# A change to a kernel

A Trainium2 kernel in raw Bass. Each change is traced through the code before it is run; then its result is given, and at the end why.

## The inputs

From the reference program:

~~~python
kernel_name = 'mk_early_fusion_d4_tok_img1024_r4_436ead'
~~~

The reference program's inputs, by name, type and shape:

~~~text
x: float32 [4, 1, 512, 256]
txt: float32 [4, 32, 256]
L0_tok_W_qkv: float32 [256, 768]
L0_tok_b_qkv: float32 [768]
L0_tok_W_out: float32 [256, 256]
L0_tok_b_out: float32 [256]
L0_tok_ln_gamma: float32 [256]
L0_tok_ln_beta: float32 [256]
L0_attn_Wqkv: float32 [768, 256]
L0_attn_Wout: float32 [256, 256]
L0_attn_alpha: float32 [16, 8]
L0_attn_beta: float32 [16, 8]
L0_ffn_t_emb: float32 [4, 256]
L0_ffn_sw1: float32 [256, 512]
L0_ffn_sb1: float32 [512]
L0_ffn_sw3: float32 [256, 512]
L0_ffn_sb3: float32 [512]
L0_ffn_sw2: float32 [512, 256]
L0_ffn_sb2: float32 [256]
L0_ffn_w1: float32 [8, 256, 256]
L0_ffn_b1: float32 [8, 256]
L0_ffn_w2: float32 [8, 256, 256]
L0_ffn_b2: float32 [8, 256]
L1_attn_Wq: float32 [256, 256]
L1_attn_Wk: float32 [256, 256]
L1_attn_Wv: float32 [256, 256]
L1_attn_Wo: float32 [256, 256]
L1_ffn_enc_w: float32 [256, 512]
L1_ffn_enc_b: float32 [512]
L1_ffn_s2c_w: float32 [512, 64]
L1_ffn_s2c_b: float32 [64]
L1_ffn_r_w1: float32 [64, 64]
L1_ffn_r_b1: float32 [64]
L1_ffn_r_w2: float32 [64, 8]
L1_ffn_r_b2: float32 [8]
L1_ffn_e_w1: float32 [8, 64, 256]
L1_ffn_e_b1: float32 [8, 256]
L1_ffn_e_w2: float32 [8, 256, 64]
L1_ffn_e_b2: float32 [8, 64]
L1_ffn_c2s_w: float32 [64, 512]
L1_ffn_c2s_b: float32 [512]
L1_ffn_dec_w: float32 [512, 256]
L1_ffn_dec_b: float32 [256]
L1_ffn_ln_g: float32 [256]
L1_ffn_ln_b: float32 [256]
L2_attn_Wq: float32 [256, 1024]
L2_attn_Wk: float32 [256, 1024]
L2_attn_Wv: float32 [256, 1024]
L2_attn_Wr: float32 [1024, 256]
L2_ffn_ln1_g: float32 [256]
L2_ffn_ln1_b: float32 [256]
L2_ffn_Wqkv: float32 [256, 768]
L2_ffn_bqkv: float32 [768]
L2_ffn_Wo: float32 [256, 256]
L2_ffn_bo: float32 [256]
L2_ffn_ln2_g: float32 [256]
L2_ffn_ln2_b: float32 [256]
L2_ffn_gate_w: float32 [256, 8]
L2_ffn_W1: float32 [8, 256, 1024]
L2_ffn_b1: float32 [8, 1024]
L2_ffn_W2: float32 [8, 1024, 256]
L2_ffn_b2: float32 [8, 256]
L2_ffn_rW1: float32 [256, 1024]
L2_ffn_rb1: float32 [1024]
L2_ffn_rW2: float32 [1024, 256]
L2_ffn_rb2: float32 [256]
L2_ffn_coef_w: float32 [256, 2]
L2_ffn_coef_b: float32 [2]
L3_attn_ln_g: float32 [256]
L3_attn_ln_b: float32 [256]
L3_attn_w_qkv: float32 [768, 256]
L3_attn_b_qkv: float32 [768]
L3_attn_w_ent: float32 [1, 256]
L3_attn_b_ent: float32 [1]
L3_attn_w_out: float32 [256, 256]
L3_attn_b_out: float32 [256]
L3_ffn_w12: float32 [8, 1024, 256]
L3_ffn_w3: float32 [8, 256, 512]
L3_ffn_gate_w: float32 [8, 256]
~~~

## The kernel

This version passes the check below. Parts that the changes do not touch are left out, as marked.

~~~python
import concourse.bass as bass
from concourse import mybir
from contextlib import ExitStack, contextmanager
F32 = mybir.dt.float32
BF16 = mybir.dt.bfloat16
F32R = mybir.dt.float32r
ALU = mybir.AluOpType
ACT = mybir.ActivationFunctionType
AX = mybir.AxisListType
P = 128
B = 4
S_IMG, S_TXT = 512, 32
T = S_IMG + S_TXT
D = 256
KC = D // P
# ... lines 16 to 18 left out
E = 8
# ... lines 20 to 40 left out
STACKS = {"k": (K_PARTS, PART_ROWS), "q": (Q_PARTS, P), "b": (BIAS_PARTS, P)}
# ... lines 42 to 54 left out
def stage(nc, label):
    numbers = []
    with ExitStack() as scope:
        def sb(name, shape, dt):
            return scope.enter_context(nc.sbuf_tensor(f"{label}_{name}", shape, dt))
        def sem(name):
            s = scope.enter_context(nc.semaphore(f"{label}_{name}"))
            numbers.append(s.num)
            return s
# ... lines 64 to 66 left out
class Chain:
    def __init__(self, eng, sem):
        self.eng, self.sem, self.n = eng, sem, 0
    def __call__(self, ins):
        self.n += 1
        ins.then_inc(self.sem, 1)
        self.eng.wait_ge(self.sem, self.n)
def layer_norm(nc, env, label, src, dst, n, eps, gamma=None, beta=None, add_to=None,
               prefetch=()):
# ... lines 76 to 78 left out
    with stage(nc, label) as (block, sb, sem):
# ... lines 80 to 83 left out
        if prefetch:
            @block.sync
            def _(sp):
                for to, of in prefetch:
                    sp.dma_start(to, of).then_inc(prefetched, 16)
                sp.wait_ge(prefetched, 16 * len(prefetch))
# ... lines 90 to 105 left out
        def _(act):
            act.preload_act_table_set("natural_log_exp_and_others")
            for i, (a, b) in enumerate(pieces):
                act.wait_ge(centered, i + 1)
                act.activation(square[:, :, a:b], dst[:, :, a:b], ACT.Square).then_inc(squared, 1)
# ... lines 111 to 140 left out
def attention_order(wide, poly, bias, heads, nch, parts):
# ... lines 142 to 156 left out
        before = None
# ... lines 158 to 173 left out
    else:
        sides = "kqb" if bias else "kq"
        steps += [("dense", side, 0) for side in sides]
        first = ahead(0)
# ... lines 178 to 180 left out
        before, norm = None, None
# ... lines 182 to 209 left out
def attention(nc, env, label, x, n, wqkv, out, causal=False, poly=False, bias=False, wide=False,
# ... lines 211 to 220 left out
    cut = 256 if causal and not wide else n // 2
# ... lines 222 to 239 left out
    with stage(nc, label) as (block, sb, sem):
        sides = () if wide else ("kqb" if bias else "kq")
        high = {s: sb(f"high_{s}", [P, KC, n], F32R) for s in sides}
        low = {s: sb(f"low_{s}", [P, KC, n], F32R) for s in sides}
# ... lines 244 to 260 left out
        pool_step, dve_step = sem("pool_step"), sem("dve_step")
# ... lines 262 to 277 left out
        def mask_into(pe, use, pieces, t, mask):
            lo = toks[t][1]
            first = toks[t][0] + lo
# ... lines 281 to 287 left out
        if prefetch:
            @block.sync
            def _(sp):
                for dst, src in prefetch:
                    sp.dma_start(dst, src).then_inc(prefetched, 16)
                sp.wait_ge(prefetched, 16 * len(prefetch))
        @block.tensor
        def _(pe):
            for step in steps:
# ... lines 297 to 311 left out
                elif kind == "value":
                    _, t, w, _ = step
                    a = toks[t][0]
                    width = 512 if wide else D + (1 if gate else 0)
# ... lines 316 to 429 left out
        def _(act):
            for step in steps:
# ... lines 432 to 444 left out
                elif kind == "stack":
                    _, side, g, h, _ = step
                    if wide:
# ... lines 448 to 450 left out
                        dst, done = (kst, k_high) if side == "k" else (qst, q_high)
                        act.activation(two(dst[g % 2][:, h, :]), both(use, 0, P, n // 2), ACT.Copy).then_inc(done, 1)
# ... lines 453 to 457 left out
                elif kind == "prob":
# ... lines 459 to 466 left out
                    dst = prob[lo:P, (block_no % 2) * heads + h, :]
# ... lines 468 to 479 left out
                elif kind == "ocopy":
# ... lines 481 to 499 left out
                    if cut * 2 == n:
                        act.activation(two(osum[:, g % 2, :]), ps[:, k:k + 2, 0:cut], ACT.Copy).then_inc(sums_copied, 1)
# ... lines 502 to 505 left out
                elif kind == "mrow":
# ... lines 507 to 510 left out
                    src = ps[:, b0:b0 + k, :].bitcast(BF16)
                    act.activation(qst2[g % 2][MAX_ROW:MAX_ROW + 3, h:h + k, :],
                                   src[MAX_ROW:MAX_ROW + 3, :, 0:n], ACT.Copy).then_inc(mrows_ready, 1)
# ... lines 514 to 574 left out
        def _(dve):
            chain = Chain(dve, dve_step)
            for no, step in enumerate(steps):
# ... lines 578 to 580 left out
                if kind == "dense":
                    _, side, mc, _ = step
                    dve.wait_ge(high_ready[side], mc + 1)
                    dve.scalar_tensor_tensor(out=two(low[side][:, mc, :]), in0=both(use, 0, P, n // 2),
                                             scalar=vec({"q": bq, "k": bk, "b": "zero"}[side], mc),
                                             in1=two(high[side][:, mc, :].bitcast(F32)), op0=ALU.add,
                                             op1=ALU.subtract).then_inc(low_ready[side], 1)
                elif kind == "value":
# ... lines 589 to 592 left out
                    src = ps[lo:P, bank(use, 0), 0:nh * hd].rearrange("p (h d) -> p h d", h=nh)
                    dst = value[lo:P, t, w * nh:(w + 1) * nh, 0:hd]
# ... lines 595 to 602 left out
                    if gate:
# ... lines 604 to 606 left out
                        dve.tensor_scalar(dst, dst, gates[lo:P, t:t + 1], None, ALU.mult).then_inc(values_ready, 1)
                elif kind == "stack" and wide:
                    _, side, g, h, _ = step
                    if side == "k":
                        dve.wait_ge(k_high, g + 1)
                        dve.tensor_tensor(two(kst2[g % 2][0:hd, h, :]), both(use, 0, hd, n // 2),
                                          two(kst[g % 2][0:hd, h, :].bitcast(F32)), ALU.subtract).then_inc(k_stacked, 1)
                    else:
                        dve.wait_ge(q_high, g + 1)
                        dve.tensor_tensor(two(qst[g % 2][hd:P, h, :]), both(use, hd, P, n // 2),
                                          two(qst[g % 2][hd:P, h, :].bitcast(F32)), ALU.subtract).then_inc(q_stacked, 1)
# ... lines 618 to 645 left out
def out_projection(nc, env, label, o, n, wo, res, dst, bo="zero", factor=None, parts=4):
    ps, vec = env["ps"], env["vec"]
    pieces = [(0, n // 2), (n // 2, n)]
    with stage(nc, label) as (block, sb, sem):
# ... lines 650 to 660 left out
        def _(dve):
            chain = Chain(dve, step)
            for mc in range(KC):
                dve.wait_ge(projected, mc + 1)
                src = ps[:, 2 * mc:2 * mc + 2, 0:n // 2]
# ... lines 666 to 669 left out
                else:
                    chain(dve.tensor_scalar(scaled[:, :, :], src, vec(bo, mc), factor, ALU.add, ALU.mult))
                    chain(dve.tensor_tensor(d, r, scaled[:, :, :], ALU.add))
def hash_ffn(nc, env, label, x, h, w):
    ps, vec = env["ps"], env["vec"]
    fc, n = 4, T
    half, per = n // 2, n // E
    slots = 4
    pieces = [(0, half), (half, n)]
    steps = [(k, f) for f in range(fc) for k in "ab"] + [("c", mc) for mc in range(KC)]
    for e in range(E):
# ... lines 681 to 683 left out
    steps.append(("d", E - 1))
    def mine(t, c, e):
        lo, hi = sorted((3 * e % E, (3 * e + 3) % E))
        return t[:, c, :].rearrange("p (j r) -> p r j", r=E)[:, lo:hi + 1:hi - lo, :]
    with stage(nc, label) as (block, sb, sem):
        w1 = sb("w1", [P, E, KC, D], F32)
        w2 = sb("w2", [P, E, KC, D], F32)
        gated = sb("gated", [P, fc, n], F32)
        silu = sb("silu", [P, fc, n], F32)
        hidden = sb("hidden", [P, 2, KC, 2 * per], F32)
# ... lines 694 to 696 left out
        w1_loaded = [sem(f"w1_loaded{e}") for e in range(E)]
        w2_loaded = [sem(f"w2_loaded{e}") for e in range(E)]
        silu_ready, gated_ready, hidden_ready, step = map(sem, ("silu_ready", "gated_ready", "hidden_ready", "step"))
        @block.sync
        def _(sp):
            for e in range(E):
                sp.dma_start(w1[:, e, :, :], w["f0_w1"][e].rearrange("(c p) n -> p c n", p=P)).then_inc(w1_loaded[e], 16)
                sp.dma_start(w2[:, e, :, :], w["f0_w2"][e].rearrange("(c p) n -> p c n", p=P)).then_inc(w2_loaded[e], 16)
        @block.tensor
        def _(pe):
            for use, (kind, k) in enumerate(steps):
# ... lines 708 to 710 left out
                if kind in "ab":
                    m = w["f0_sw1"] if kind == "a" else w["f0_sw3"]
                    for i, (a, b) in enumerate(pieces):
                        for c in range(KC):
                            mm = pe.matmul(ps[:, 2 * s + i, 0:half], m[:, c, k * P:k * P + P], x[:, c, a:b],
                                           start=(c == 0), stop=(c == KC - 1))
                elif kind == "c":
                    pe.wait_ge(gated_ready, fc)
                    for i, (a, b) in enumerate(pieces):
                        for f in range(fc):
                            mm = pe.matmul(ps[:, 2 * s + i, 0:half], w["f0_sw2"][:, f, k * P:k * P + P],
                                           gated[:, f, a:b], start=(f == 0), stop=(f == fc - 1))
                elif kind == "u":
                    pe.wait_ge(w1_loaded[k], 16)
                    for f in range(KC):
                        for c in range(KC):
                            mm = pe.matmul(ps[:, 2 * s + f, 0:2 * per].rearrange("p (r j) -> p r j", r=2),
                                           w1[:, k, c, f * P:f * P + P], mine(x, c, k),
                                           start=(c == 0), stop=(c == KC - 1))
                else:
                    pe.wait_ge(w2_loaded[k], 16)
                    pe.wait_ge(hidden_ready, k + 1)
                    for mc in range(KC):
                        for f in range(KC):
                            mm = pe.matmul(ps[:, 2 * s + mc, 0:2 * per], w2[:, k, f, mc * P:mc * P + P],
                                           hidden[:, k % 2, f, :], start=(f == 0), stop=(f == KC - 1))
                mm.then_inc(filled[s], 1)
        @block.scalar
        def _(act):
            for use, (kind, k) in enumerate(steps):
                s = use % slots
                if kind == "a":
                    act.wait_ge(filled[s], use // slots + 1)
                    act.activation(silu[:, k, :].rearrange("p (i w) -> p i w", i=2), ps[:, 2 * s:2 * s + 2, 0:half],
                                   ACT.Silu, bias=vec("f0_sb1", k)).then_inc(silu_ready, 1)
                    act.wait_ge(silu_ready, k + 1)
                    act.sem_inc(freed[s], 1)
                elif kind == "u":
# ... lines 749 to 752 left out
                    for f in range(KC):
                        a = act.activation(hidden[:, k % 2, f, :], ps[:, 2 * s + f, 0:2 * per], ACT.Gelu,
# ... lines 755 to 759 left out
        def _(dve):
            chain = Chain(dve, step)
            for use, (kind, k) in enumerate(steps):
                s = use % slots
                src = ps[:, 2 * s:2 * s + 2, 0:half]
                if kind == "b":
                    dve.wait_ge(filled[s], use // slots + 1)
                    dve.wait_ge(silu_ready, k + 1)
                    dve.scalar_tensor_tensor(out=gated[:, k, :].rearrange("p (i w) -> p i w", i=2), in0=src,
# ... lines 769 to 773 left out
                elif kind == "c":
                    dve.wait_ge(filled[s], use // slots + 1)
                    chain(dve.tensor_scalar(tmp[:, :].rearrange("p (i w) -> p i w", i=2), src, vec("f0_sb2", k), 0.5,
# ... lines 777 to 779 left out
                elif kind == "d":
                    dve.wait_ge(filled[s], use // slots + 1)
                    for mc in range(KC):
# ... lines 783 to 787 left out
def dense_layers(nc, env, label, layers):
    ps, vec = env["ps"], env["vec"]
# ... lines 790 to 792 left out
    with stage(nc, label) as (block, sb, sem):
# ... lines 794 to 796 left out
        def _(pe):
            for use, (li, mc) in enumerate(steps):
                src, rows, weight, m, _, _, _, _ = layers[li]
                s = use % slots
                if mc == 0 and use:
                    pe.wait_ge(evacuated, use)
                elif use >= slots:
                    pe.wait_ge(evacuated, use - slots + 1)
                kcs = src.shape[1]
                for i in range(2):
                    for k in range(kcs):
                        mm = pe.matmul(ps[0:m, 2 * s + i, 0:half], weight[0:rows, k, mc * P:mc * P + m],
                                       src[0:rows, k, i * half:(i + 1) * half], start=(k == 0), stop=(k == kcs - 1))
                mm.then_inc(filled[s], 1)
        @block.scalar
        def _(act):
            for use, (li, mc) in enumerate(steps):
                _, _, _, m, _, dst, func, b = layers[li]
                s = use % slots
                act.wait_ge(filled[s], use // slots + 1)
# ... lines 817 to 823 stand in the diff
    slots = 2
    toks = chunks(T)
    nt = len(toks)
    ne = E + (1 if dense_expert else 0)
    xk = x.shape[1]
    rk = route_x.shape[1]
    rw = E + (2 if dense_expert else 0)
# ... lines 831 to 837 stand in the diff
            if e == 0 and f == early:
                steps += [("turn", 0, 0), ("spread", 0, 0)]
            if e and f == 0:
                steps.append(("spread", e, 0))
            steps.append(("up", e, f))
            if gated:
                steps.append(("up2", e, f))
    if early == hidden_chunks:
        at = 1 + early
        steps[at:at] = [("turn", 0, 0), ("spread", 0, 0)]
    routed = steps.index(("spread", 0, 0))
    hid_bufs = 4
    split = xrows == P
    lag = 2 if split else 1
    with stage(nc, label) as (block, sb, sem):
        logits = sb("logits", [P, nt, rw], F32)
        names = ("left", "chosen", "first", "key", "weight", "pick1")
        left, chosen, first, key, weight, pick1 = [sb(k, [P, nt, E], F32) for k in names]
        top1, top2, mk, total, inv = [sb(k, [P, nt, 1], F32) for k in ("top1", "top2", "mk", "total", "inv")]
        cmax, csum, cinv = [sb(k, [P, nt, 1], F32) for k in ("cmax", "csum", "cinv")]
        coef = sb("coef", [P, nt, 2], F32)
# ... lines 859 to 865 stand in the diff
        if split:
            x_parts = [sb(f"x_{k}", [P, xk, T], F32R) for k in ("high", "low")]
            w1_parts = [sb(f"w1_{k}", [P, 2, xk, width], F32R) for k in ("high", "low")]
# ... lines 869 to 875 stand in the diff
        route_loaded, b2_loaded, prefetched = sem("route_loaded"), sem("b2_loaded"), sem("prefetched")
        w1_loaded = [sem(f"w1_loaded{i}") for i in range(2)]
        w2_loaded = [sem(f"w2_loaded{i}") for i in range(2)]
        chain_sem, logits_ready, exp_ready, diff_ready, comb_ready, comb_t_ready = map(
            sem, ("chain", "logits_ready", "exp_ready", "diff_ready", "comb_ready", "comb_t_ready"))
        cleared, spread_ready, act_ready, hidden_ready, expert_up, down_done, acc_ready, out_step = map(
# ... lines 882 to 896 stand in the diff
                if e == 2:
                    for dst, src in prefetch:
                        sp.dma_start(dst, src).then_inc(prefetched, 16)
                if e >= 2 and split:
# ... lines 901 to 907 stand in the diff
                    sp.wait_ge(w2_split, e)
                sp.dma_start(w2b[:, e % w2_bufs, :, :], w2[e].rearrange("(c p) n -> p c n", p=P))\
                    .then_inc(w2_loaded[e % 2], 16)
            if prefetch:
                sp.wait_ge(prefetched, 16 * len(prefetch))
        def last_read(use):
            kind, e, f = steps[use]
            no = e * hidden_chunks + f
            return {"logit": (logits_read, 1), "turn": (comb_t_ready, 2), "spread": (spread_ready, e + 1),
                    "up": (act_ready, no + 1), "up2": (product_ready, no + 1)}[kind]
# ... lines 918 to 936 stand in the diff
        def _(pe):
            def down(e, f):
                pe.wait_ge(hidden_ready, e * hidden_chunks + f + 1)
                if f == 0 and split:
                    pe.wait_ge(w2_split, e + 1)
                elif f == 0:
                    pe.wait_ge(w2_loaded[e % 2], 16 * (e // 2 + 1))
                no = e * hidden_chunks + f
                last = no == ne * hidden_chunks - 1 and b2 is None
                for mc in range(mcs):
                    for i in range(2):
                        if split:
                            for j, (w, hid) in enumerate(products(w2_parts, hidden_parts)):
                                mm = pe.matmul(acc(mc, i), w[:, e % 2, f, mc * P:mc * P + om],
                                               hid[:, no % hid_bufs, i * half:(i + 1) * half],
                                               start=(no == 0 and j == 0), stop=(last and j == 2))
                            continue
                        mm = pe.matmul(acc(mc, i), w2b[:, e % 2, f, mc * P:mc * P + om],
                                       hidden[:, no % hid_bufs, i * half:(i + 1) * half], start=(no == 0), stop=last)
                mm.then_inc(down_done, 1)
            pending = []
            for use, (kind, e, f) in enumerate(steps):
                s = use % slots
# ... lines 960 to 966 stand in the diff
                                           w_route[0:route_rows, k, :], start=(k == 0), stop=(k == rk - 1),
                                           skip_group_check=True)
                elif kind == "turn":
                    pe.wait_ge(comb_ready, 1)
                    for t, (a, rows) in enumerate(toks):
                        i = a // BANK
                        mm = pe.transpose(ps[0:9, 2 * s + i, a - i * BANK:a - i * BANK + rows], comb[0:rows, t, :],
                                          c32("ident")[0:rows, 0:rows])
                elif kind == "spread":
                    if e == 0:
                        pe.wait_ge(comb_t_ready, 2)
                    for i in range(2):
                        mm = pe.matmul(ps[:, 2 * s + i, 0:half], c32("pick")[0:9, e * P:e * P + P],
                                       comb_t[:, i * half:(i + 1) * half], start=True, stop=True)
                else:
                    if f == 0 and kind == "up" and split:
                        pe.wait_ge(*((w1_split, e) if e else (w1_first_split, 1)))
                        if e == 0:
                            pe.wait_ge(x_split, 1)
                    elif f == 0 and kind == "up":
                        pe.wait_ge(w1_loaded[e % 2], 16 * (e // 2 + 1))
                    off = (hidden_chunks * P if kind == "up2" else 0) + f * P
                    for i in range(2):
                        for k in range(xk):
                            if split:
                                for j, (w, xp) in enumerate(products(w1_parts, x_parts)):
                                    mm = pe.matmul(ps[:, 2 * s + i, 0:half], w[:, e % 2, k, off:off + P],
                                                   xp[:, k, i * half:(i + 1) * half], start=(k == 0 and j == 0),
                                                   stop=(k == xk - 1 and j == 2))
                                continue
                            mm = pe.matmul(ps[:, 2 * s + i, 0:half], w1b[0:xrows, e % 2, k, off:off + P],
                                           x[0:xrows, k, i * half:(i + 1) * half], start=(k == 0), stop=(k == xk - 1))
                mm.then_inc(filled[s], 1)
                if kind == ("up2" if gated else "up"):
                    pending.append((e, f))
                    while len(pending) > lag and use > routed:
                        down(*pending.pop(0))
            while pending:
                down(*pending.pop(0))
            if b2 is not None:
                pe.wait_ge(b2_loaded, 16)
                for mc in range(mcs):
                    for i in range(2):
                        mm = pe.matmul(acc(mc, i), b2_rows[0:ne, mc * P:mc * P + om],
                                       comb_t[0:ne, i * half:(i + 1) * half], start=False, stop=True)
                mm.then_inc(acc_ready, 1)
            else:
                pe.wait_ge(down_done, ne * hidden_chunks)
                pe.sem_inc(acc_ready, 1)
        @block.scalar
        def _(act):
            def high_part(no):
                act.wait_ge(weighted, no + 1)
                if no >= hid_bufs:
# ... lines 1021 to 1031 stand in the diff
                a = act.activation(coef[:, :, :], coef[:, :, :], ACT.Exp)
            a.then_inc(exp_ready, 1)
            for use, (kind, e, f) in enumerate(steps):
                s = use % slots
                no = e * hidden_chunks + f
                src = ps[:, 2 * s:2 * s + 2, 0:half]
                if kind == "turn":
                    act.wait_ge(filled[s], use // slots + 1)
                    act.activation(comb_t[:, 0:BANK], ps[0:9, 2 * s, :], ACT.Copy).then_inc(comb_t_ready, 1)
                    act.activation(comb_t[:, BANK:T], ps[0:9, 2 * s + 1, 0:T - BANK], ACT.Copy).then_inc(comb_t_ready, 1)
                elif kind == "spread":
                    act.wait_ge(filled[s], use // slots + 1)
                    if e >= 2:
# ... lines 1045 to 1050 stand in the diff
                        act.wait_ge(hidden_ready, no - hid_bufs + 1)
                    elif no >= hid_bufs:
                        act.wait_ge(down_done, no - hid_bufs + 1)
                    dst = (gate_act if gated else hidden)[:, no % hid_bufs, :]
                    args = {} if b1 is None else {"bias": vec(b1, no)}
                    act.activation(dst.rearrange("p (i w) -> p i w", i=2), src, func, **args).then_inc(act_ready, 1)
                    if split:
# ... lines 1058 to 1063 stand in the diff
        def _(dve):
            chain = Chain(dve, chain_sem)
            def low_part(no):
                dve.wait_ge(high_ready, no + 1)
                b = no % hid_bufs
                dve.tensor_tensor(hidden_parts[1][:, b, :], hidden[:, b, :], hidden_parts[0][:, b, :].bitcast(F32),
                                  ALU.subtract).then_inc(hidden_ready, 1)
            def over_experts(t):
                return t[:, :, 0:1].to_broadcast([P, nt, E])
            chain(dve.memset(logits[:, :, :], 0.0))
            chain(dve.memset(comb[:, :, :], 0.0))
            dve.wait_ge(filled[0], 1)
            for t, (a, rows) in enumerate(toks):
                chain(dve.tensor_copy(logits[0:rows, t, :], ps[0:rows, 0, 16 * t:16 * t + rw]))
            dve.sem_inc(logits_read, 1)
            if route_b:
                bias_row = row(route_b)
                nb = 2 if dense_expert else E
                off = E if dense_expert else 0
                for t in range(nt):
                    chain(dve.tensor_tensor(logits[:, t, off:off + nb], logits[:, t, off:off + nb], bias_row, ALU.add))
            lg = logits[:, :, 0:E]
            chain(dve.tensor_reduce(top1[:, :, :], lg, op=ALU.max, axis=AX.X))
            chain(dve.tensor_tensor(left[:, :, :], lg, over_experts(top1), ALU.subtract))
            if dense_expert:
                lc = logits[:, :, E:E + 2]
                chain(dve.tensor_reduce(cmax[:, :, :], lc, op=ALU.max, axis=AX.X))
                chain(dve.tensor_tensor(coef[:, :, :], lc, cmax[:, :, 0:1].to_broadcast([P, nt, 2]), ALU.subtract))
            dve.sem_inc(diff_ready, 1)
            if split:
                dve.wait_ge(x_high_ready, 1)
                dve.tensor_tensor(x_parts[1][:, :, :], x[:, :, :], x_parts[0][:, :, :].bitcast(F32), ALU.subtract)\
                    .then_inc(x_split, 1)
                dve.wait_ge(w1_high_ready, 1)
                dve.tensor_tensor(w1_parts[1][:, 0, :, :], w1b[:, 0, :, :], w1_parts[0][:, 0, :, :].bitcast(F32),
                                  ALU.subtract).then_inc(w1_first_split, 1)
            def pick_first(dst, of, best):
# ... lines 1101 to 1104 left out
                chain(dve.tensor_tensor(dst, key[:, :, :], over_experts(mk), ALU.is_equal))
            pick_first(pick1[:, :, :], lg, top1)
            if top == 2:
# ... lines 1108 to 1110 left out
                pick_first(first[:, :, :], chosen[:, :, :], top2)
                chain(dve.tensor_tensor(pick1[:, :, :], pick1[:, :, :], first[:, :, :], ALU.add))
            dve.wait_ge(exp_ready, 1)
            if top == 2:
# ... lines 1115 to 1117 left out
                chain(dve.tensor_tensor(comb[:, :, 0:E], weight[:, :, :], over_experts(inv), ALU.mult))
            else:
# ... lines 1120 to 1125 left out
                chain(dve.tensor_tensor(comb[:, :, 0:E], pick1[:, :, :], over_experts(inv), ALU.mult))
                chain(dve.tensor_copy(comb[:, :, E:E + 1], coef[:, :, 1:2]))
            dve.sem_inc(comb_ready, 1)
            for use, (kind, e, f) in enumerate(steps):
                s = use % slots
                no = e * hidden_chunks + f
                if kind != ("up2" if gated else "up"):
                    continue
                buf = hidden[:, no % hid_bufs, :]
                weights = spread[:, e % 2, :]
                dve.wait_ge(act_ready, no + 1)
                if gated:
                    g = gate_act[:, no % hid_bufs, :]
                    dve.wait_ge(filled[s], use // slots + 1)
                    if no >= hid_bufs and not split:
                        dve.wait_ge(down_done, no - hid_bufs + 1)
                    dve.tensor_tensor(buf.rearrange("p (i w) -> p i w", i=2), ps[:, 2 * s:2 * s + 2, 0:half],
                                      g.rearrange("p (i w) -> p i w", i=2), ALU.mult).then_inc(product_ready, 1)
                    dve.wait_ge(product_ready, no + 1)
                if f == 0:
                    dve.wait_ge(spread_ready, e + 1)
                if not split:
                    dve.tensor_tensor(buf, buf, weights, ALU.mult).then_inc(hidden_ready, 1)
                    continue
                dve.tensor_tensor(buf, buf, weights, ALU.mult).then_inc(weighted, 1)
                if no:
                    low_part(no - 1)
            if split:
                low_part(ne * hidden_chunks - 1)
            dve.wait_ge(acc_ready, 1)
            for mc in range(mcs):
                src = ps[0:om, 4 + 2 * mc:6 + 2 * mc, 0:half]
                finish(dve, chain, mc, src)
def build(nc, a):
# ... lines 1160 to 1163 left out
    with ExitStack() as scope:
        def sb(name, shape, dt=F32):
            return scope.enter_context(nc.sbuf_tensor(name, shape, dt))
        ps = scope.enter_context(nc.psum_tensor("banks", [P, 8, BANK], F32))
        vectors, rows = sb("vectors", [P, vec_n]), sb("rows", [P, row_n])
        consts, consts16 = sb("consts", [P, c_n]), sb("consts16", [P, c16_n], BF16)
        h, xa, xb = sb("h", [P, KC, T]), sb("xa", [P, KC, T]), sb("xb", [P, KC, T])
        ab = sb("alpha_beta_sb", [24, D])
        wqkv = [sb(f"wqkv{k}", [P, KC, 3 * D + 1]) for k in range(2)]
        wo = [sb(f"wo{k}", [P, 4, D]) for k in range(2)]
        place = {"tok": 0, "a0": 1, "a1": 0, "a2": 1, "a3": 0}
# ... lines 1175 to 1185 left out
        def weights(label):
            k = place[label]
            width = a[f"{label}_qkv"].shape[-1]
            return [(wqkv[k][:, :, 0:width], a[f"{label}_qkv"]), (wo[k][:, :, :], a[f"{label}_o"])]
        env = {"ps": ps, "vec": vec, "row": row, "c": c, "c16": c16, "pick_parts": pick_parts, "alpha_beta": ab}
        with stage(nc, "load") as (block, sb2, sem):
            loads = [(vectors[:, :], a["vectors"]), (rows[:, :], a["rows"]), (consts[:, :], a["consts"]),
                     (consts16[:, :], a["consts16"]), (ab[:, :], a["alpha_beta"])]
            loads += weights("tok")
            raw = {k: sb2(f"raw_{k}", [P, 2, 8, w], F32) for k, (_, w) in STACKS.items()}
            loaded, stacks_loaded = sem("loaded"), sem("stacks_loaded")
            rounded = sem("rounded")
            @block.sync
            def _(sp):
                for k, t in raw.items():
                    sp.dma_start(t[:, :, :, :], a[f"stack_{k}"]).then_inc(stacks_loaded, 16)
                for dst, src in loads:
                    sp.dma_start(dst, src).then_inc(loaded, 16)
                sp.wait_ge(loaded, 16 * len(loads))
            @block.vector
            def _(dve):
                dve.wait_ge(stacks_loaded, 16 * len(raw))
                for k, t in raw.items():
                    dve.tensor_copy(stacks[k][:, :, :, :], t[:, :, :, :]).then_inc(rounded, 1)
        with nc.Fori(0, B) as b:
            with stage(nc, "input") as (block, _, sem):
                loaded = sem("loaded")
                @block.sync
                def _(sp):
                    sp.dma_start(h[:, :, 0:S_IMG], a["x"][b]).then_inc(loaded, 16)
                    sp.dma_start(h[:, :, S_IMG:T], a["txt"][b]).then_inc(loaded, 16)
                    sp.wait_ge(loaded, 32)
            def small_attention(label, x, n, res, dst, bo="zero", factor=None, gamma=None, **kw):
                o = scope2.enter_context(nc.sbuf_tensor(f"{label}_o", [P, 4, n], F32))
                k = place[label]
                attention(nc, env, label, x, n, wqkv[k], o, **kw)
                out_projection(nc, env, f"{label}_out", o, n, wo[k], res, dst, bo=bo, factor=factor)
            with ExitStack() as scope2:
                small_attention("tok", h, S_IMG, h, h, bo="tok_bo", bq="tok_bq", bk="tok_bk", bv="tok_bv",
                                exp_scale=HD ** -0.5, prefetch=weights("a0"))
            layer_norm(nc, env, "ln_tok", h, h, S_IMG, "eps5", "tok_g", "tok_b")
            layer_norm(nc, env, "ln_a0", h, xa, T, "eps5")
            with ExitStack() as scope2:
                small_attention("a0", xa, T, h, h, causal=True, bias=True, exp_scale=HD ** -0.5,
                                prefetch=weights("a1"))
            with ExitStack() as scope2:
                f0 = {k: scope2.enter_context(nc.sbuf_tensor(f"{k}_sb", list(a[k].shape), F32))
                      for k in ("f0_sw1", "f0_sw3", "f0_sw2")}
                layer_norm(nc, env, "ln_f0", h, xa, T, "eps5",
                           prefetch=[(t[:, :, :], a[k]) for k, t in f0.items()])
                hash_ffn(nc, env, "f0", xa, h, {**f0, "f0_w1": a["f0_w1"], "f0_w2": a["f0_w2"]})
            layer_norm(nc, env, "ln_a1", h, xa, T, "eps5")
            with ExitStack() as scope2:
                small_attention("a1", xa, T, h, h, causal=True, poly=True, exp_scale=HD ** -0.5,
                                prefetch=weights("a2"))
            with ExitStack() as scope2:
                def sb2(name, shape):
                    return scope2.enter_context(nc.sbuf_tensor(name, shape, F32))
                f1 = {k: sb2(f"{k}_sb", list(a[k].shape)) for k in
                      ("f1_enc_w", "f1_s2c_w", "f1_r_w1", "f1_c2s_w", "f1_dec_w")}
                spikes = sb2("spikes", [P, 4, T])
                cont, rh, moe_out = sb2("cont", [64, 1, T]), sb2("rh", [64, 1, T]), sb2("moe_out", [64, 1, T])
                layer_norm(nc, env, "ln_f1", h, xa, T, "eps5",
                           prefetch=[(t[:, :, :], a[k]) for k, t in f1.items()])
                dense_layers(nc, env, "f1_in", [
                    (xa, P, f1["f1_enc_w"], P, 4, spikes, ACT.Sigmoid, "f1_enc"),
                    (spikes, P, f1["f1_s2c_w"], 64, 1, cont, ACT.Identity, "f1_s2c"),
                    (cont, 64, f1["f1_r_w1"], 64, 1, rh, ACT.Relu, "f1_rb1")])
                def keep(dve, chain, mc, src):
                    chain(dve.tensor_copy(moe_out[:, 0, :].rearrange("p (i w) -> p i w", i=2), src))
                moe(nc, env, "m1", cont, 64, rh, 64, a["f1_r_w2"], "f1_rb2", 2, a["f1_e_w1"], a["f1_e_w2"], 2, 64,
                    ACT.Relu, b1="f1_eb1", b2=a["f1_e_b2"], finish=keep)
# ... lines 1258 to 1270 stand in the diff
            layer_norm(nc, env, "ln_a2x", h, xa, T, "eps5")
            layer_norm(nc, env, "ln_a2", xa, xb, T, "eps5", "a2_g1", "a2_b1")
# ... lines 1273 to 1297 stand in the diff
                def _(sp):
                    sp.dma_start(a["out"][b], h[:, :, :]).then_inc(stored, 16)
                    sp.wait_ge(stored, 16)
def kernel(**inputs):
    import ml_dtypes
    import numpy as np
    import concourse.bacc as bacc
    from concourse.bass_utils import run_bass_kernel_spmd
    i = {k: np.asarray(v) for k, v in inputs.items()}
    f32 = np.float32
    def halves(w, p=P):
        return np.ascontiguousarray(w.reshape(-1, p, w.shape[-1]).transpose(1, 0, 2))
    def by_partition(v, p=P):
        v = v.reshape(-1, p).T
        return np.concatenate([v, np.zeros((P - p, v.shape[1]), f32)]) if p < P else v
    def head_rows(w):
        out = np.zeros((4, VW, 4, w.shape[-1]), f32)
        out[:, :HD] = w.reshape(4, 4, HD, -1).transpose(1, 2, 0, 3)
        return out.reshape(P, 4, -1)
    def twice(w):
        return np.repeat(w.reshape(D, NH, 1, HD2), 2, 2).reshape(D, -1)
    tok_w = i["L0_tok_W_qkv"].reshape(D, NH, 3, HD).transpose(0, 2, 1, 3).reshape(D, 3 * D)
    tok_b = i["L0_tok_b_qkv"].reshape(NH, 3, HD).transpose(1, 0, 2).reshape(3, D)
    a2_b = i["L2_ffn_bqkv"].reshape(3, D)
    a3_b = i["L3_attn_b_qkv"].reshape(3, D)
    vectors = {
        "zero": np.zeros((P, 4), f32), "eps5": np.full((P, 1), 1e-5, f32), "eps6": np.full((P, 1), 1e-6, f32),
# ... lines 1325 to 1333 left out
        "f1_g": by_partition(i["L1_ffn_ln_g"]), "f1_b": by_partition(i["L1_ffn_ln_b"]),
        "a2_g1": by_partition(i["L2_ffn_ln1_g"]), "a2_b1": by_partition(i["L2_ffn_ln1_b"]),
        "a2_bq": by_partition(a2_b[0]), "a2_bk": by_partition(a2_b[1]), "a2_bo": by_partition(i["L2_ffn_bo"]),
        "a2_g2": by_partition(i["L2_ffn_ln2_g"]), "a2_b2": by_partition(i["L2_ffn_ln2_b"]),
        "f2_b1": np.concatenate([by_partition(i["L2_ffn_b1"]), by_partition(i["L2_ffn_rb1"])], 1),
# ... lines 1339 to 1341 left out
    rows = {"tok_bv": tok_b[2], "a2_bv": a2_b[2], "a3_bv": a3_b[2], "f1_rb2": i["L1_ffn_r_b2"],
            "f2_coefb": i["L2_ffn_coef_b"], "a3_ent": i["L3_attn_b_ent"], "falling": np.arange(E, 0, -1, dtype=f32)}
# ... lines 1344 to 1365 left out
    consts = {"mean": np.full((P, P), 1 / D, f32), "ident": eye, "sum_rows": sum_rows, "trig_k": trig_k,
# ... lines 1367 to 1370 left out
    for side, (order, width) in STACKS.items():
        stacks[side] = np.zeros((P, 2, 8, width), f32)
# ... lines 1373 to 1386 left out
    arrays = {
        "x": np.ascontiguousarray(i["x"].reshape(B, S_IMG, KC, P).transpose(0, 3, 2, 1)),
        "txt": np.ascontiguousarray(i["txt"].reshape(B, S_TXT, KC, P).transpose(0, 3, 2, 1)),
# ... lines 1390 to 1394 left out
        "alpha_beta": ab.reshape(24, D),
# ... lines 1396 to 1402 left out
        "w2_qkv": halves(np.concatenate([twice(i["L2_attn_Wq"]), twice(i["L2_attn_Wk"]), i["L2_attn_Wv"]], 1)),
# ... lines 1404 to 1411 left out
        "f2_route": np.concatenate([i["L2_ffn_gate_w"], i["L2_ffn_coef_w"]], 1),
        "f2_w1": np.concatenate([i["L2_ffn_W1"], i["L2_ffn_rW1"][None]]),
        "f2_w2": np.concatenate([i["L2_ffn_W2"], i["L2_ffn_rW2"][None]]),
        "f2_b2": np.concatenate([i["L2_ffn_b2"], i["L2_ffn_rb2"][None]]),
        "f3_route": i["L3_ffn_gate_w"].T, "f3_w1": i["L3_ffn_w12"].transpose(0, 2, 1),
        "f3_w2": i["L3_ffn_w3"].transpose(0, 2, 1),
# ... lines 1418 to 1420 left out
    for name, v in arrays.items():
        v = np.ascontiguousarray(v)
        fed[f"in_{name}"] = v
        aps[name] = nc.dram_tensor(f"in_{name}", v.shape, mybir.dt.from_np(v.dtype), kind="ExternalInput").ap()
    aps["out"] = nc.dram_tensor("out_0", (B, P, KC, T), F32, kind="ExternalOutput").ap()
# ... lines 1426 to 1428 left out
    return np.ascontiguousarray(got.transpose(0, 3, 2, 1).reshape(B, T, D))
~~~

## The check

Each version is built for the chip and then run in the instruction-level simulator with its race detector on. The run must end, and the outputs must be finite and agree with the reference within bounds. A version can fail by a data race, a semaphore race, a deadlock, NaN or inf, wrong values, a read of memory that it has not written, or a refusal by the build. The simulator fills memory that was never written with NaN and refuses most reads of bytes that still belong to an earlier tile. The race detector takes semaphore waits and drains, with what follows from them, as order. Queue order serves between TensorE's matmuls and transposes, except in the row-tile case below; on another engine it does not order a compute instruction's write after an earlier compute instruction's read, whatever the distance. It also counts as data races, when nothing orders them, two engines on one PSUM bank and 32-partition quadrant, reads included; two matmuls from different row tiles of one tiling mode into one bank and quadrant; and two Pool instructions in which different Q7 cores both read or both write the same 16 partitions, the cores being counted from each operand's start partition. A wait on an engine's compute instruction covers its earlier compute instructions. Most reads of SBUF or PSUM bytes last written under another tensor's name are refused, padding included.

## Change 1, to the kernel above

~~~diff
--- before.py
+++ after.py
@@ -817,7 +817,7 @@
                 act.activation(dst[0:m, mc, :].rearrange("p (i w) -> p i w", i=2), ps[0:m, 2 * s:2 * s + 2, 0:half],
                                func, bias=vec(b, mc)[0:m]).then_inc(evacuated, 1)
 def moe(nc, env, label, x, xrows, route_x, route_rows, route_w, route_b, top, w1, w2, hidden_chunks, outw, func,
-        b1=None, b2=None, dense_expert=False, gated=False, finish=None,
+        b1=None, b2=None, dense_expert=False, gated=False, finish=None, loaded=None,
         prefetch=()):
     ps, vec, c32, row = env["ps"], env["vec"], env["c"], env["row"]
     half = T // 2
@@ -831,7 +831,7 @@
     width = hidden_chunks * (2 if gated else 1) * P
     mcs = -(-outw // P)
     om = min(outw, P)
-    early = 1 if gated else min(3, hidden_chunks)
+    early = 1 if gated else min(4, hidden_chunks)
     steps = [("logit", 0, 0)]
     for e in range(ne):
         for f in range(hidden_chunks):
@@ -859,7 +859,7 @@
         comb = sb("comb", [P, nt, 9], F32)
         comb_t = sb("comb_t", [9, T], F32)
         spread = sb("spread", [P, 2, T], F32)
-        w1b = sb("w1b", [P, 2, xk, width], F32)
+        w_route, w1b = loaded or (sb("w_route", [P, rk, rw], F32), sb("w1b", [P, 2, xk, width], F32))
         w2_bufs = 1 if split else 2
         w2b = sb("w2b", [P, w2_bufs, hidden_chunks, outw], F32)
         hidden = sb("hidden", [P, hid_bufs, T], F32)
@@ -869,7 +869,6 @@
             w2_parts = [sb(f"w2_{k}", [P, 2, hidden_chunks, outw], F32R) for k in ("high", "low")]
             hidden_parts = [sb(f"hidden_{k}", [P, hid_bufs, T], F32R) for k in ("high", "low")]
         gate_act = sb("gate_act", [P, hid_bufs, T], F32) if gated else None
-        w_route = sb("w_route", [P, rk, rw], F32)
         b2_rows = sb("b2_rows", [9, outw], F32) if b2 is not None else None
         filled = [sem(f"filled{i}") for i in range(slots)]
         logits_read, product_ready = sem("logits_read"), sem("product_ready")
@@ -882,15 +881,15 @@
             sem, ("cleared", "spread_ready", "act_ready", "hidden_ready", "expert_up", "down_done", "acc_ready",
                   "out_step"))
         x_high_ready, x_split, weighted, high_ready = map(sem, ("x_high_ready", "x_split", "weighted", "high_ready"))
-        pool_step, w1_split, w2_split = sem("pool_step"), sem("w1_split"), sem("w2_split")
-        w1_high_ready, w1_first_split = sem("w1_high_ready"), sem("w1_first_split")
+        w1_split, w2_split = sem("w1_split"), sem("w2_split")
+        w1_high_ready, w2_high_ready = sem("w1_high_ready"), sem("w2_high_ready")
+        w1_first_split = sem("w1_first_split")
         acc = lambda mc, i: ps[0:om, 4 + 2 * mc + i, 0:half]
         @block.sync
         def _(sp):
-            if split:
-                sp.dma_start(w1b[:, 0, :, :], w1[0].rearrange("(c p) n -> p c n", p=P)).then_inc(w1_loaded[0], 16)
-            sp.dma_start(w_route[0:route_rows, :, :], route_w.rearrange("(c p) n -> p c n", p=route_rows))\
-                .then_inc(route_loaded, 16)
+            if not loaded:
+                sp.dma_start(w_route[0:route_rows, :, :], route_w.rearrange("(c p) n -> p c n", p=route_rows))\
+                    .then_inc(route_loaded, 16)
             if b2 is not None:
                 sp.dma_start(b2_rows[0:ne, :], b2).then_inc(b2_loaded, 16)
             for e in range(ne):
@@ -901,7 +900,7 @@
                     sp.wait_ge(*((w1_first_split, 1) if e == 2 else (w1_split, e - 2)))
                 elif e >= 2:
                     sp.wait_ge(down_done, (e - 1) * hidden_chunks)
-                if e or not split:
+                if e or not loaded:
                     sp.dma_start(w1b[0:xrows, e % 2, :, :], w1[e].rearrange("(c p) n -> p c n", p=xrows))\
                         .then_inc(w1_loaded[e % 2], 16)
                 if e and split:
@@ -918,19 +917,14 @@
         if split:
             @block.gpsimd
             def _(pool):
-                chain = Chain(pool, pool_step)
                 for e in range(ne):
-                    for raw, parts, loaded, done in ((w1b, w1_parts, w1_loaded, w1_split),
-                                                     (w2b, w2_parts, w2_loaded, w2_split)):
+                    for raw, parts, high_ready_w, done in ((w1b, w1_parts, w1_high_ready, w1_split),
+                                                           (w2b, w2_parts, w2_high_ready, w2_split)):
                         if e == 0 and raw is w1b:
                             continue
-                        pool.wait_ge(loaded[e % 2], 16 * (e // 2 + 1))
-                        if e >= 2:
-                            pool.wait_ge(down_done, (e - 1) * hidden_chunks)
-                        high, low = parts[0][:, e % 2, :, :], parts[1][:, e % 2, :, :]
-                        raw = raw[:, e % raw.shape[1], :, :]
-                        chain(pool.tensor_copy(high, raw))
-                        pool.tensor_tensor(low, raw, high.bitcast(F32), ALU.subtract).then_inc(done, 1)
+                        pool.wait_ge(high_ready_w, e + 1)
+                        pool.tensor_tensor(parts[1][:, e % 2, :, :], raw[:, e % raw.shape[1], :, :],
+                                           parts[0][:, e % 2, :, :].bitcast(F32), ALU.subtract).then_inc(done, 1)
         def products(w, x):
             return ((w[0], x[0]), (w[0], x[1]), (w[1], x[0]))
         @block.tensor
@@ -960,7 +954,8 @@
                 if use >= slots:
                     pe.wait_ge(*last_read(use - slots))
                 if kind == "logit":
-                    pe.wait_ge(route_loaded, 16)
+                    if not loaded:
+                        pe.wait_ge(route_loaded, 16)
                     for t, (a, rows) in enumerate(toks):
                         for k in range(rk):
                             mm = pe.matmul(ps[0:rows, 2 * s, 16 * t:16 * t + rw], route_x[0:route_rows, k, a:a + rows],
@@ -1021,11 +1016,19 @@
                     act.wait_ge(down_done, no - hid_bufs + 1)
                 act.activation(hidden_parts[0][:, no % hid_bufs, :], hidden[:, no % hid_bufs, :], ACT.Copy)\
                     .then_inc(high_ready, 1)
+            def high_weights(e, second):
+                raw, parts = (w2b, w2_parts) if second else (w1b, w1_parts)
+                if e >= 2:
+                    act.wait_ge(down_done, (e - 1) * hidden_chunks)
+                if e or second:
+                    act.wait_ge((w2_loaded if second else w1_loaded)[e % 2],
+                                16 * (e // 2 + (1 if second or e % 2 else 0)))
+                act.activation(parts[0][:, e % 2, :, :], raw[:, e % raw.shape[1], :, :], ACT.Copy)\
+                    .then_inc(w2_high_ready if second else w1_high_ready, 1)
             whole = []
             if split:
                 act.activation(x_parts[0][:, :, :], x[:, :, :], ACT.Copy).then_inc(x_high_ready, 1)
-                act.wait_ge(w1_loaded[0], 16)
-                act.activation(w1_parts[0][:, 0, :, :], w1b[:, 0, :, :], ACT.Copy).then_inc(w1_high_ready, 1)
+                high_weights(0, False)
             act.wait_ge(diff_ready, 1)
             a = act.activation(weight[:, :, :], left[:, :, :], ACT.Exp)
             if dense_expert:
@@ -1045,6 +1048,8 @@
                         act.wait_ge(hidden_ready, (e - 1) * hidden_chunks)
                     act.activation(spread[:, e % 2, :].rearrange("p (i w) -> p i w", i=2), src, ACT.Copy)\
                         .then_inc(spread_ready, 1)
+                    while len(whole) > 1:
+                        high_part(whole.pop(0))
                 elif kind == "up":
                     act.wait_ge(filled[s], use // slots + 1)
                     if no >= hid_bufs and split:
@@ -1058,6 +1063,12 @@
                         whole.append(no)
                         while len(whole) > 1 and use > routed:
                             high_part(whole.pop(0))
+                        if no == 0:
+                            high_weights(0, True)
+                        if f == 2 and e + 1 < ne:
+                            high_weights(e + 1, False)
+                        if f == hidden_chunks - 1 and e + 1 < ne:
+                            high_weights(e + 1, True)
             for no in whole:
                 high_part(no)
         @block.vector
@@ -1258,13 +1269,13 @@
                 dense_layers(nc, env, "f1_out", [
                     (moe_out, 64, f1["f1_c2s_w"], P, 4, spikes, ACT.Sigmoid, "f1_c2s"),
                     (spikes, P, f1["f1_dec_w"], P, 2, xa, ACT.Sigmoid, "f1_dec")])
-            layer_norm(nc, env, "ln_f1_out", xa, xb, T, "eps5", "f1_g", "f1_b", add_to=h)
             with ExitStack() as scope2:
                 o = scope2.enter_context(nc.sbuf_tensor("w2_o", [P, NH // 2, T], F32))
                 wr = scope2.enter_context(nc.sbuf_tensor("w2_r_sb", list(a["w2_r"].shape), F32))
                 w = scope2.enter_context(nc.sbuf_tensor("w2_qkv_sb", list(a["w2_qkv"].shape), F32))
-                layer_norm(nc, env, "ln_w2", h, xa, T, "eps5",
-                           prefetch=[(w[:, c, :], a["w2_qkv"][:, c, :]) for c in range(KC)])
+                layer_norm(nc, env, "ln_f1_out", xa, xb, T, "eps5", "f1_g", "f1_b", add_to=h,
+                           prefetch=[(w[:, 0, :], a["w2_qkv"][:, 0, :])])
+                layer_norm(nc, env, "ln_w2", h, xa, T, "eps5", prefetch=[(w[:, 1, :], a["w2_qkv"][:, 1, :])])
                 attention(nc, env, "w2", xa, T, w, o, causal=True, wide=True, exp_scale=HD2 ** -0.5,
                           prefetch=[(wr[:, :, :], a["w2_r"])])
                 out_projection(nc, env, "w2_out", o, T, wr, h, h, parts=NH // 2)
@@ -1273,25 +1284,35 @@
             with ExitStack() as scope2:
                 small_attention("a2", xb, T, xa, xa, bo="a2_bo", bq="a2_bq", bk="a2_bk", bv="a2_bv",
                                 exp_scale=HD ** -0.5, prefetch=weights("a3"))
-            layer_norm(nc, env, "ln_f2", xa, xb, T, "eps5", "a2_g2", "a2_b2")
+            def expert_inputs(stack, label, width, n):
+                route = stack.enter_context(nc.sbuf_tensor(f"{label}_route_sb", [P, KC, n], F32))
+                first = stack.enter_context(nc.sbuf_tensor(f"{label}_w1_sb", [P, 2, KC, width], F32))
+                sources = a[f"{label}_route"], a[f"{label}_w1"][0]
+                return (route, first), [(dst, src.rearrange("(c p) n -> p c n", p=P))
+                                        for dst, src in zip((route[:, :, :], first[:, 0, :, :]), sources)]
             def add_both(dve, chain, mc, src):
                 d = h[:, mc, :]
                 chain(dve.tensor_tensor(d, d, xa[:, mc, :], ALU.add))
                 d = d.rearrange("p (i w) -> p i w", i=2)
                 chain(dve.tensor_tensor(d, d, src, ALU.add))
-            moe(nc, env, "m2", xb, P, xb, P, a["f2_route"], "f2_coefb", 1, a["f2_w1"], a["f2_w2"], 8, D, ACT.Gelu,
-                b1="f2_b1", b2=a["f2_b2"], dense_expert=True, finish=add_both)
+            with ExitStack() as scope2:
+                buffers, prefetch = expert_inputs(scope2, "f2", 8 * P, E + 2)
+                layer_norm(nc, env, "ln_f2", xa, xb, T, "eps5", "a2_g2", "a2_b2", prefetch=prefetch)
+                moe(nc, env, "m2", xb, P, xb, P, a["f2_route"], "f2_coefb", 1, a["f2_w1"], a["f2_w2"], 8, D,
+                    ACT.Gelu, b1="f2_b1", b2=a["f2_b2"], dense_expert=True, finish=add_both, loaded=buffers)
             layer_norm(nc, env, "ln_a3x", h, xa, T, "eps5")
             layer_norm(nc, env, "ln_a3", xa, xb, T, "eps6", "a3_g", "a3_b")
             with ExitStack() as scope2:
                 small_attention("a3", xb, T, h, h, bo="a3_bo", factor=0.1, causal=True, bq="a3_bq", bk="a3_bk",
                                 bv="a3_bv", gate="a3_ent", exp_scale=HD ** -0.5 / 0.1)
-            layer_norm(nc, env, "ln_f3", h, xa, T, "eps5")
             def add_one(dve, chain, mc, src):
                 d = h[:, mc, :].rearrange("p (i w) -> p i w", i=2)
                 chain(dve.tensor_tensor(d, d, src, ALU.add))
-            moe(nc, env, "m3", xa, P, xa, P, a["f3_route"], None, 2, a["f3_w1"], a["f3_w2"], 4, D, ACT.Silu,
-                gated=True, finish=add_one, prefetch=weights("tok"))
+            with ExitStack() as scope2:
+                buffers, prefetch = expert_inputs(scope2, "f3", 2 * 4 * P, E)
+                layer_norm(nc, env, "ln_f3", h, xa, T, "eps5", prefetch=prefetch)
+                moe(nc, env, "m3", xa, P, xa, P, a["f3_route"], None, 2, a["f3_w1"], a["f3_w2"], 4, D, ACT.Silu,
+                    gated=True, finish=add_one, loaded=buffers, prefetch=weights("tok"))
             with stage(nc, "output") as (block, _, sem):
                 stored = sem("stored")
                 @block.sync
~~~

### Trace

1. Hunks in order.
 - `moe` signature gains `loaded=None`.
 - `early` becomes `min(4, hidden_chunks)` for the non-gated case.
 - `w_route, w1b` come from `loaded` or are allocated; the later `w_route` allocation goes.
 - Semaphores: `pool_step` goes, `w2_high_ready` comes. SP drops its early w1[0] load, and loads the route only if not `loaded`.
 - SP loads w1[e] under `if e or not loaded`.
 - Pool: the high copies, the DMA waits and the `down_done` waits go; only the low subtract stays, behind `w1_high_ready` or `w2_high_ready`.
 - PE waits `route_loaded` only if not loaded.
 - ACT: new `high_weights`, and a `high_part` drain at "spread". Calls come before the step loop, after up no=0, at f==2 and at the last f.
 - `build`: ln_f1_out moves into the w2 scope and takes half the w2_qkv prefetch. `expert_inputs` allocates route and w1 buffers outside m2 and m3, filled during ln_f2 and ln_f3.

2. Which calls see what. m1: xrows 64, `split` False, `loaded` None. Its `early` is min(4,2)=2, as min(3,2) was. SP loads route and w1[0], and PE waits `route_loaded` 16. `whole` stays empty, so the new drain does nothing. m2: split, 8 chunks, ne=9, width 1024. m3: split, gated, 4 chunks, ne=8, width 2*4*128=1024.

3. Shapes of the outside buffers. f2 route is [128,2,10], and `rw` = 8+2 = 10. The source is gate_w joined to coef_w, rearranged to p c n. f3 route has n=8 and rw=8. `first` is [128,2,2,1024], matching [P,2,xk,width]; the DMA fills `first[:, 0, :, :]`. The tuple order (route, first) matches `w_route, w1b`. In `moe` no inner function assigns `loaded` any more, because the Pool loop variable was renamed to `high_ready_w`, so the closures read the parameter.

4. Who writes slot 0 before the first read? ln_f2's SP writes it under the name f2_w1_sb and then executes `sp.wait_ge(prefetched, 16 * len(prefetch))` inside its stage. The reader is ACT in the next stage, under the same handle. The body that ends a stage is left out (lines 64 to 66). The f0 and f1 weights cross a stage boundary in the same form, read by PE without a wait of their own, so the printed kernel relies on stage ends as order. The route buffer is the same case. On later Fori trips the DMA rewrites it after the earlier stages have ended.

5. DMA counts for w1. SP with `loaded`: e=1 goes to `w1_loaded[1]`; e=2,4,6,8 go to `w1_loaded[0]`. ACT waits `16 * (e // 2 + (1 if second or e % 2 else 0))`. For e=1 that is 16; e=2, 16*1=16; e=3, 32; e=8, 64, which equals four loads. In m3, e=6 gives 48, three loads. For w2, e=0 gives 16, e=1 gives 16 and e=2 gives 32; expert 0 is loaded there, so the +1 is right. Could a second in-flight DMA fill a count? w1 e=3 is issued after `w1_split` 1, which follows Pool's subtract for e=1, which follows ACT's wait. w2 e is issued after `w2_split` e. No two transfers on one semaphore overlap.

6. Overwriting raw buffers. w1b slot 0 for e=2 waits `w1_first_split` 1: DVE's subtract, itself behind `w1_high_ready` 1, so ACT's read is also finished. Slot 1 for e=3 waits `w1_split` 1, behind ACT by `w1_high_ready` 2. The single-buffered w2b for e waits `w2_split` e, which covers ACT's and Pool's reads of e-1.

7. Overwriting the halves. ACT writes `parts[0]` slot e%2 after `down_done` (e-1)*hc, the last down of expert e-2. PE's ups of e-2 come earlier in its queue and the wait covers them. Pool also reads the high half of e-2. For w2, PE's down waited `w2_split` e-1, Pool's completion of expert e-2. For w1, PE's up waited `w1_split` e-2, or for expert 0 `w1_first_split`. Both reach ACT through `down_done`. Pool itself no longer waits `down_done` before writing `parts[1]`; does anything order it after PE's reads? Its wait `pool.wait_ge(high_ready_w, e + 1)` meets an ACT increment issued behind ACT's own `down_done` wait. Ordered. For e=1 nothing used slot 1 before.

8. The removed Pool chain ordered the high copy before the subtract. ACT now makes the high copy, and the new wait replaces that chain. Consecutive Pool subtracts write w1 low and w2 low, different bytes, with operands starting at partition 0. The ACT copies read fp32 SBUF and write F32R SBUF, the form already used for w1[0] and x; nothing touches PSUM.

9. m2 steps with early=4: use 0 logit, 1..4 up f0..f3, 5 turn, 6 spread, 7 up f4; routed=6. PE at use 5 waits last_read(3) = act_ready 3, use 6 act_ready 4, use 7 comb_t_ready 2, use 8 spread_ready 1. ACT at up f4 (no=4) waits hidden_ready 1. Can that be met? DVE's `low_part(0)` needs high_ready 1. `whole` is [0,1,2,3] at spread, and the new drain runs high_part(0), (1), (2). DVE: spread_ready 1, weighted 1; weighted 2, low_part(0); weighted 3, low_part(1) on high_ready 2. So hidden_ready 1 arrives before up f4 needs it. Then up f4 leaves [3,4] and high_part(3) waits weighted 4: DVE no=3 has act_ready 4, and low_part(2) has high_ready 3. At no=5, high_part(4) waits down_done 1; PE issues down(0) right after up f4, with `w2_split` 1 from Pool.

10. Could `high_weights` block ACT for ever? no=0: `high_weights(0, True)` needs w2 load 0, issued with no wait. f==2, e=0: needs w1 load 1, issued without a wait after w2 load 0. f==7, e=0: needs w2 load 1, behind `w2_split` 1, which Pool makes first from `w2_high_ready` 1. Pool next waits `w1_high_ready` 2, already given at f==2. Pool's order w2[0], w1[1], w2[1], w1[2] matches ACT's.

11. Middle trip, m2 e=3, f=2, no=26: `high_weights(4, False)` waits down_done 24. PE issued down(23) after up no=25, before the up no=26 that ACT has already consumed. down(23) needs hidden_ready 24, from DVE's iteration no=24, with high_ready 24 given by ACT after up no=24. The w1 load 4 waits `w1_split` 2 and, before it in SP order, `w2_split` 3 for w2 load 3; the latter follows ACT's w2 high for expert 2, made at e=1 f=7. It closes. Last: e=7 requests expert 8; at e=8 `e + 1 < ne` is false. The counts 9 for w2_split and 8 for w1_split agree with PE's waits.

12. m3: logit, up0, up2 0, turn, spread, up1; routed=4. At spread `whole` is [0], so nothing drains. ACT up1 runs high_part(0) on weighted 1; DVE needs up2 0 filled, exp_ready and spread_ready 1, all earlier. e=1, f=2, no=6: down_done 4; PE issued down(3) after up2 no=5, before up no=6. f==2 precedes f==3, so the w1, w2 order holds.

13. The w2 scope: `w[:, 0, :]` is prefetched in ln_f1_out and `w[:, 1, :]` in ln_w2, so both columns arrive before attention. Those bytes may have belonged to f1 tensors whose stages have ended. In m2 and m3 the w1b and route bytes only move from inner to outer scope, so the moe total does not grow.

14. Weighing: no fault found. The riskiest new access is Pool's write of `parts[1]` without its own `down_done` wait, closed by `pool.wait_ge(high_ready_w, e + 1)` behind `act.wait_ge(down_done, (e - 1) * hidden_chunks)`. The riskiest wait is ACT's hidden_ready at no=4, closed by the drain at "spread". The forecast is a pass.

Verdict before the run: it passes the check (chance of passing: 90 in 100).

### Result

The version passed the check.

## Why change 1 passed

A near version deadlocked:

~~~text
DeadlockException: Deadlock detected!
simulate(): machine quiescent with 34 timeline(s) still parked — deadlock:
  core 0 I-11102: parked on SemWait { wait: SyncWait { sync_type: semaphore, id: 139, ant_name: Some("m2_w2_split"), wait_mode: sem_ge_imm, wait_value: Some(2), wait_reg: None }, receive_overhead_ns: 0 }
  core 0 I-11134: parked on SemWait { wait: SyncWait { sync_type: semaphore, id: 141, ant_name: Some("m2_w2_high_ready"), wait_mode: sem_ge_imm, wait_value: Some(2), wait_reg: None }, receive_overhead_ns: 35 }
[cut]
~~~

From that version to this one:

~~~diff
--- before.py
+++ after.py
@@ -1049,4 +1049,6 @@
                     act.activation(spread[:, e % 2, :].rearrange("p (i w) -> p i w", i=2), src, ACT.Copy)\
                         .then_inc(spread_ready, 1)
+                    while len(whole) > 1:
+                        high_part(whole.pop(0))
                 elif kind == "up":
                     act.wait_ge(filled[s], use // slots + 1)
~~~

In m2 `early` is 4, equal to `hid_bufs = 4`. The steps therefore run logit, up 0 to 3, turn, spread, up 4, with `routed` = 6. During ups 0 to 3 the guard `use > routed` is false, so ACT ends them with `whole` = [0, 1, 2, 3].

At up 4, ACT executes `act.wait_ge(hidden_ready, no - hid_bufs + 1)`, value 1, before any `high_part` of that step. DVE raises that count only in `low_part(0)`, which waits `high_ready` 1, and ACT alone raises `high_ready`, in `high_part`. The line that keeps it right is the added `while len(whole) > 1:` drain after the spread copy. It runs high parts 0, 1 and 2 before that wait, since `spread_ready` 1 lets DVE raise `weighted`.

Without it ACT waits on its own later work. The near run's message fits. ACT never reaches f = 7, where `high_weights(e + 1, True)` gives `w2_high_ready` 2. So an instruction, likely Pool's, parks on `m2_w2_high_ready` 2, and another, likely SP's before w2 load 2, parks on `m2_w2_split` 2. Both are downstream. The printed part does not show ACT's own wait, so the root follows from the code.

On a chip. No chip run of this version is shown, and a pass in the simulator leaves that open.

The trace in hindsight. The forecast was right. Step 9 decided it: it listed `whole` as [0, 1, 2, 3], asked whether hidden_ready 1 can be met at no=4, and closed that with the spread drain, the exact line the near version lacks. Step 14 named that wait as the riskiest.



Step 4 rested on left-out lines for the order at a stage's end, and step 13 leaned on the same for bytes reused from ended stages. The pass settles both for the simulator, along with the Pool write order of step 7 and the load counts of step 5.

To carry over. When early steps are reordered or deepened in a software pipeline, compare the number of items queued before the drain starts with the buffer count, and check that an engine's reuse wait does not depend on work that the same engine has still deferred.
